# A change to a kernel

A Trainium2 kernel in raw Bass. Each change is traced through the code before it is run; then its result is given, and at the end why.

## The inputs

From the reference program:

~~~python
kernel_name = 'mk_sandwich_d1_jaxref_r8_5be1b3'
~~~

The reference program's inputs, by name, type and shape:

~~~text
L0_attn_hidden_states: float32 [2, 2048, 256]
L0_attn_ln_w: float32 [256]
L0_attn_ln_b: float32 [256]
L0_attn_W_in: float32 [256, 1288]
L0_attn_dt_bias: float32 [8]
L0_attn_A_log: float32 [8]
L0_attn_D: float32 [8]
L0_attn_norm_w: float32 [512]
L0_attn_W_out: float32 [512, 256]
L0_attn_fc1_w: float32 [256, 1024]
L0_attn_fc1_b: float32 [1024]
L0_attn_fc2_w: float32 [1024, 256]
L0_attn_fc2_b: float32 [256]
L0_ffn_gate_w: float32 [8, 256]
L0_ffn_w1: float32 [8, 176, 256]
L0_ffn_w2: float32 [8, 176, 256]
L0_ffn_w3: float32 [8, 256, 176]
L0_ffn_sw1: float32 [352, 256]
L0_ffn_sw2: float32 [352, 256]
L0_ffn_sw3: float32 [256, 352]
~~~

## The kernel

This version passes the check below. Parts that the changes do not touch are left out, as marked.

~~~python
from contextlib import ExitStack
import numpy as np
import concourse.bass as bass
from concourse import mybir
F32 = mybir.dt.float32
F32R = mybir.dt.float32r
BF16 = mybir.dt.bfloat16
I32 = mybir.dt.int32
U32 = mybir.dt.uint32
ALU = mybir.AluOpType
ACT = mybir.ActivationFunctionType
AX_X = mybir.AxisListType.X
P = 128
DM = 256
KD = DM // P
NH, HD, NG, JH = 8, 64, 2, 4
DI = NH * HD
XB = NG * HD
INTER = 1024
KF = INTER // P
CH = 4
TB = CH * P
NE, EI = 8, 176
EK = EI // 2
SI = 2 * EI
SM = -(-SI // P)
SL = SI - (SM - 1) * P
SH = 2 * SI + NE
XL, YL = 8, 8
KT1 = 16
# ... lines 31 to 41 left out
        self.eng, self.sem, self.per, self.base, self.n = eng, sem, per, 0, 0
# ... lines 43 to 53 left out
    def wait(self, carry=None):
# ... lines 55 to 58 left out
        assert self.n == self.per, self.n
def slot_tiles(tokens):
    most = (2 * tokens + NE * (P - 1)) // P
    return -(-most // 8) * 8
def build(nc, x, w_in, w_out, fc1, fc2, w12, w3, cst, rows, sel, out):
    NT = x.shape[0] // P
    NB = NT // CH
# ... lines 66 to 72 stand in the diff
        def sb(name, shape, dt=F32):
            return ctx.enter_context(nc.sbuf_tensor(name, shape, dt))
        def bank(name):
            return ctx.enter_context(nc.psum_tensor(name, [P, 512], F32))
        def sem(name):
            return ctx.enter_context(nc.semaphore(name))
        xa = sb("xa", [P, NT + CH, DM])
        cs = sb("cs", [P, NC_C])
        rw = sb("rw", [P, NC_R])
        nhalf = sb("nhalf", [P, CH])
        keep = sb("keep", [P, NB], I32)
        v = sb("v", [P, CH, DM])
        mvf_all = sb("mvf_all", [P, CH + NT + CH, 2])
        rsf_all = sb("rsf_all", [P, CH + NT + CH])
# ... lines 87 to 91 left out
        at = [2 * KD * sum(SPLIT[:q]) for q in range(len(SPLIT) + 1)]
        first_part = ctx.enter_context(ExitStack())
        def sa(name, shape, dt=F32):
            return first_part.enter_context(nc.sbuf_tensor(name, shape, dt))
        split_w = sa("split_w", [P, at[-1]], F32R)
        z_r, c_r, fc1_r = (split_w[:, at[q]:at[q + 1]].rearrange("p (a k n) -> p a k n", a=2, k=KD)
                           for q in range(len(SPLIT)))
        late = sa("late", [P, (KF + DI // P) * DM])
        fc2_s = late[:, 0:KF * DM].rearrange("p (k n) -> p k n", k=KF)
        wout_s = late[:, KF * DM:].rearrange("p (k n) -> p k n", k=DI // P)
        split_h = sa("split_h", [P, 2 * KD * TB], F32R)
        hr = split_h[:].rearrange("p (a k n) -> p a k n", a=2, k=KD)
        win_s = sa("win_s", [P, KD, XBD + P])
# ... lines 105 to 113 left out
        hsT = sa("hsT", [P, KD, TB])
        high = sa("high", [P, 1], I32)
        xbd = sa("xbd", [P, CH, XBD])
        cT = sa("cT", [P, JH, TB])
        bT = sa("bT", [P, TB])
        sz = sa("sz", [P, CH, DI])
        mid = sa("mid", [P, 2 * KF * TB])
        gT = mid[:, 0:KF * TB].rearrange("p (f t) -> p f t", f=KF)
        sel_f = gT[0:3 * NH, 0:NH * P // TB, :].rearrange("p k t -> p (k t)")
# ... lines 123 to 127 left out
        L = mid[:, KF * TB:].rearrange("p (h t) -> p h t", h=NH)
# ... lines 129 to 131 left out
        M = sa("M", [P, 2, NH, P])
        raw = mid[:, KF * TB:KF * TB + KD * sum(SPLIT)]
        made = mid[:, NH * P:NH * P + KD * (SPLIT[0] + SPLIT[1])]
        two = lambda ap: ap.rearrange("p (k n) -> p k n", k=KD)
        z_w, c_w, fc1_w = (two(raw[:, o:o + KD * n]) for o, n in (
            (0, DI), (KD * DI, DI - P), (KD * (2 * DI - P), INTER)))
        weight_splits = [(z_w, two(made[:, 0:KD * DI]), z_r), (c_w, two(made[:, KD * DI:]), c_r),
                         (fc1_w, two(M[:].rearrange("p a h t -> p (a h t)")), fc1_r)]
        hs_made = M[:, 0].rearrange("p h t -> p (h t)").rearrange("p (k n) -> p k n", k=KD)
        S = sa("S", [P, JH, P])
# ... lines 142 to 148 left out
        ub = sa("ub", [P, DM])
        o = sa("o", [P, DM])
        st3 = sa("st3", [P, 6])
        mv3 = sa("mv3", [P, 2])
        r3 = sa("r3", [P, 2])
        stf = sa("stf", [P, CH, 6])
# ... lines 155 to 162 stand in the diff
        eidf = sb("eidf", [P, SJ + 4])
        eid = sb("eid", [P, SJ + 4], I32)
        gidx = sb("gidx", [P, SJ], I32)
        sidx = sb("sidx", [P, SJ], I32)
        base = sb("base", [P, SJ])
        pcol = sb("pcol", [P, 3])
# ... lines 169 to 175 stand in the diff
        he_sh = sb("he_sh", [P, 4, TB])
        v2 = hs_sh[:].rearrange("p a t -> p (a t)").rearrange("p (c d) -> p c d", c=CH)
        vv = [v, v2]
        lgT = [he_sh[SL:SL + NE, q, :] for q in range(2)]
        hb = he_sh[:].rearrange("p a t -> p (a t)")
        xsT = hb[:, 0:2 * DM].rearrange("p (a k t) -> p a k t", a=2, k=KD)
# ... lines 182 to 193 stand in the diff
        posf = sr("posf", [P, 2, NT])
        pos = sr("pos", [P, 2, NT], I32)
        pj = sr("pj", [P, 2, 2 * NT], I32)
# ... lines 197 to 205 stand in the diff
        yl = sb("yl", [P, YL, 2 * DM])
        sl = sb("sl", [P, YL, DM])
        acc = sb("acc", [P, YL, DM])
        st5 = sb("st5", [P, YL, 6])
        mv5 = sb("mv5", [P, YL, 2])
        r5 = sb("r5", [P, 2, 4, 4])
        W = [bank(f"W{k}") for k in range(3)]
        X = [bank(f"X{k}") for k in range(2)]
        Y, I, O = bank("Y"), bank("I"), bank("O")
        OB = [W[0], O]
        YO = [O, Y]
        TT = [[X[1], X[0]], [W[1], W[0]]]
        GB = [W[2], Y]
        H1 = [W[0], W[2]]
        H2 = [W[1], X[0], X[1]]
        OUT = [O, Y]
# ... lines 222 to 228 stand in the diff
        mv_ready = sem("mv_ready")
        made_ready, lo_ready, hi_ready = sem("made_ready"), sem("lo_ready"), sem("hi_ready")
        carry = sem("carry")
        dve_st, pool_norm, rs1_ready, dx_ready = sem("dve_st"), sem("pool_norm"), sem("rs1_ready"), sem("dx_ready")
        vt_done, xb_done, ct_done, bt_done = sem("vt_done"), sem("xb_done"), sem("ct_done"), sem("bt_done")
        z_done, pt_done, cum_done, fc1_done = sem("z_done"), sem("pt_done"), sem("cum_done"), sem("fc1_done")
# ... lines 235 to 241 left out
        gelu_ready, scan_done, m_ready = sem("gelu_ready"), sem("scan_done"), sem("m_ready")
# ... lines 243 to 247 left out
        vf_ready, tr_done, fhi_ready, flo_ready = sem("vf_ready"), sem("tr_done"), sem("fhi_ready"), sem("flo_ready")
        g3_done, hs3_ready, lgt_ready, lg_done, lg_ready = (
            sem("g3_done"), sem("hs3_ready"), sem("lgt_ready"), sem("lg_done"), sem("lg_ready"))
# ... lines 251 to 257 left out
        h1_done, h2_done, sil_ready, hes_ready, w3_done, yst_ready, out_used = (
            sem("h1_done"), sem("h2_done"), sem("sil_ready"), sem("hes_ready"), sem("w3_done"),
# ... lines 260 to 267 left out
        mixed, mv_done, sc5_ready, nrm_ready, out_ready = (
            sem("mixed"), sem("mv_done"), sem("sc5_ready"),
            sem("nrm_ready"), sem("out_ready"))
        x_d = x.rearrange("(t p) d -> p t d", p=P)
        out_d = out.rearrange("(t p) d -> p t d", p=P)
        xn_d = xn_dram.rearrange("(t p) d -> p t d", p=P)
# ... lines 274 to 288 stand in the diff
            return 16 * sum(1 + from_store(r) for r in range(s % YL, s + 1, YL))
        block = ctx.enter_context(nc.Block())
        @block.sync
        def _(sp):
            sp.dma_start(cs[:], cst).then_inc(s_cs, 16)
            sp.dma_start(xa[:, 0:CH, :], x_d[:, 0:CH, :]).then_inc(s_x, 16)
            sp.wait_ge(s_x, 16)
            with sp.Fori(1, NB) as i:
                sp.dma_start(xa[:, bass.ts(i, CH), :], x_d[:, bass.ts(i, CH), :]).then_inc(s_x, 16)
                sp.wait_ge(s_x, i * 16 + 16)
                sp.sem_inc(carry, 1)
            sp.dma_start(xa[:, NT:NT + CH, :], x_d[:, 0:CH, :]).then_inc(s_x, 16)
            sp.wait_ge(fc1_done, NB * KF)
# ... lines 302 to 331 stand in the diff
                sp.wait_ge(landed, 16 * (SJ // 4))
            for b in range(2):
                sp.wait_ge(s_ysd[b], 16 * HB)
            def load_late(s):
                t = late_tile(s)
                sp.dma_start(yl[:, s % YL, :], yr_d[:, t, :]).then_inc(s_yl[s % YL], 16)
                if from_store(s):
                    sp.dma_start(sl[:, s % YL, :], ys_d[:, t, :]).then_inc(s_yl[s % YL], 16)
            def store_late(s):
                t = late_tile(s)
                sp.wait_ge(out_ready, s + 1)
                sp.dma_start(out_d[:, t, :], xa[:, t, :]).then_inc(s_out, 16)
            LAG = 6
# ... lines 345 to 354 stand in the diff
                if s >= LAG:
                    store_late(s - LAG)
            for s in range(NT - LAG, NT):
                store_late(s)
            sp.wait_ge(s_out, 16 * NT)
        @block.tensor
        def _(pe):
# ... lines 362 to 384 left out
            def xbd_of(n, c):
                for k in range(KD):
                    mm = pe.matmul(X[c % 2][:, 0:XBD], hsT[:, k, c * P:(c + 1) * P],
                                   win_s[:, k, 0:XBD], start=(k == 0), stop=(k == KD - 1))
                mm.then_inc(xb_done, 1)
            def three(bk, pairs):
                for k, (a, a_lo, b, b_lo) in enumerate(pairs):
                    pe.matmul(bk[:, :], a, b, start=(k == 0), stop=False)
                    pe.matmul(bk[:, :], a_lo, b, start=False, stop=False)
                    mm = pe.matmul(bk[:, :], a, b_lo, start=False, stop=(k == KD - 1))
                return mm
            def by_weights(w, n):
                return [(w[:, 0, k, n], w[:, 1, k, n], hr[:, 0, k, :], hr[:, 1, k, :]) for k in range(KD)]
            def ct_of(n, j):
                if j > 0:
                    three(W[j % 3], by_weights(c_r, slice((j - 1) * P, j * P))).then_inc(ct_done, 1)
                    return
                for k in range(KD):
                    mm = pe.matmul(W[j % 3][:, :], win_s[:, k, XBD:XBD + P],
                                   hsT[:, k, :], start=(k == 0), stop=(k == KD - 1))
# ... lines 405 to 415 left out
            with pe.Fori(0, NB) as i:
# ... lines 417 to 429 left out
                for c in range(CH):
# ... lines 431 to 436 left out
                    t = slice(c * P, (c + 1) * P)
                    three(W[(c + 1) % 3], [(hr[:, 0, k, t], hr[:, 1, k, t], z_r[:, 0, k, :], z_r[:, 1, k, :])
                                           for k in range(KD)]).then_inc(z_done, 1)
# ... lines 440 to 451 left out
                for f in range(KF):
# ... lines 453 to 456 left out
                    three(W[(f + 2) % 3], by_weights(fc1_r, slice(f * P, (f + 1) * P))).then_inc(fc1_done, 1)
# ... lines 458 to 526 left out
            def turn_block(n):
                pe.wait_ge(vf_ready, 4 * n + 4)
                if n >= 2:
                    pe.wait_ge(flo_ready, 2 * (n - 1))
                for k in range(KD):
                    for c in range(CH):
                        mm = pe.transpose(TT[n % 2][k][:, c * P:(c + 1) * P], vv[n % 2][:, c, k * P:(k + 1) * P], ident)
                    mm.then_inc(tr_done, 1)
            def in_three(bk, q, cols):
                return three(bk, [(wsh[:, 0, k, cols], wsh[:, 1, k, cols], fr[q][:, 0, k, :], fr[q][:, 1, k, :]) for k in range(KD)])
            def third_part(n):
                pe.wait_ge(fhi_ready, 2 * n + 2)
                pe.wait_ge(flo_ready, 2 * n + 2)
                if n == 0:
                    pe.wait_ge(wsh_hi, 1)
                    pe.wait_ge(wsh_lo, 1)
# ... lines 543 to 549 stand in the diff
                    at_ = (n * CH + c) * NE
                    mm = pe.transpose(I[:, at_:at_ + NE], lgT[n % 2][:, c * P:(c + 1) * P], ident[SL:SL + NE, SL:SL + NE])
                mm.then_inc(lg_done, 1)
            turn_block(0)
            for n in range(NB):
                if n + 1 < NB:
                    turn_block(n + 1)
                third_part(n)
                if n >= 1:
                    logits(n - 1)
            logits(NB - 1)
            def halves(q, m):
                if q == 0 and m == 0:
# ... lines 563 to 577 stand in the diff
                pe.wait_ge(hes_ready, 3 * q + 3)
                if 1 <= q <= HB:
                    pe.wait_ge(yst_ready, 2 * q)
                if q > HB:
                    pe.wait_ge(out_used, 2 * (q - HB))
                for c in range(CH):
                    for m in range(SM):
                        mm = pe.matmul(OUT[c // 2][:, (c % 2) * DM:(c % 2 + 1) * DM],
                                       he_sh[0:rows_of(m), (3 * q + m) % 4, c * P:(c + 1) * P], w3_sh[0:rows_of(m), m, :],
                                       start=(m == 0), stop=(m == SM - 1))
                    if c % 2 == 1:
                        mm.then_inc(w3_done, 1)
            def ranks():
                pe.wait_ge(mm_ready, 1)
                pe.matmul(I[:, 0:NT * NE], cs[:, C_INCL:C_INCL + P], RT[7], start=True, stop=True).then_inc(rk_done, 1)
                pe.matmul(I[:, NT * NE:2 * NT * NE], cs[:, C_ONES:C_ONES + P], RT[7], start=True, stop=True).then_inc(rk_done, 1)
            def inverse(r):
# ... lines 595 to 597 left out
                for u in range(KT1):
                    mm = pe.matmul(I[:, 0:2 * SJ], one_s[:, r % 2, u, :], val_j[:, r % 2, u, :, :].rearrange("p a j -> p (a j)"),
                                   start=(r == 0 and u == 0), stop=(r == 2 * NT // KT1 - 1 and u == KT1 - 1))
                mm.then_inc(inv_done, 1)
            def turn_x(n, slot):
                for k in range(KD):
                    mm = pe.transpose(I[:, k * P:(k + 1) * P], xl[:, slot, k * P:(k + 1) * P], ident)
                mm.then_inc(xt_done, 1)
            halves(0, 0)
            halves(0, 1)
            halves(0, 2)
            halves(1, 0)
            ranks()
            down(0)
            halves(1, 1)
            halves(1, 2)
            halves(2, 0)
            down(1)
# ... lines 616 to 629 stand in the diff
                mm.then_inc(h12_done, 1)
            def turn(n, a):
                pe.wait_ge(he_ready, n)
                for k in range(2):
                    mm = pe.transpose(X[a][0:EK, k * P:(k + 1) * P], he[:, a, k * EK:(k + 1) * EK], ident)
                mm.then_inc(het_done, 1)
            def expert_of(n):
                return pe.value_load(eid[0:1, bass.ds(n, 1)], min_val=0, max_val=NE - 1)
            def eid_first(e, q):
                first(n, W[q % 2], xsT[:, q % 2], bass.ds(e * (2 * EI), 2 * EI), 2 * EI)
            pe.wait_ge(s_w12, 16)
# ... lines 641 to 650 left out
            pe.wait_ge(yst_ready, 2 * HB)
            held = [pe.alloc_register(f"expert{k}") for k in range(3)]
            def held_value(k):
                return pe.snap(held[k]).with_bounds(min_val=0, max_val=NE - 1)
            for k in range(3):
                pe.reg_load(held[k], eid[0:1, k:k + 1])
            with pe.Fori(0, SJ // 8) as j:
                es = {k: held_value(k) for k in range(3)}
                for q in range(8):
# ... lines 660 to 671 left out
                    for k in range(2):
                        mm = pe.matmul(YO[q % 2][:, 0:DM], heT[:, q % 2, k, :],
                                       w3_s[:, bass.ds(e * 2 + k, 1), :].rearrange("p s d -> p (s d)"),
                                       start=(k == 0), stop=(k == 1))
                    mm.then_inc(ry_done, 1)
                    pe.wait_ge(xt_ready, n + 4)
                    pe.wait_ge(he_ready, n + 2)
                    eid_first(e3, q + 3)
            pe.wait_ge(he_ready, SJ + 2)
# ... lines 681 to 689 stand in the diff
                halves(q, 1)
                halves(q, 2)
            down(NB - 1)
        @block.vector
        def _(dve):
            ch = Chain(dve, dve_step, 37)
# ... lines 696 to 727 left out
            dve.tensor_scalar(keep[:], cs[:, C_KEEP:C_KEEP + NB], -1.0, None, ALU.mult).then_inc(dve_init, 1)
# ... lines 729 to 741 left out
            def split(src, made, parts_, n):
                cols = src.shape[2]
                dve.tensor_tensor(made.bitcast(I32), src.bitcast(I32), high[:].unsqueeze(2).broadcast_to([P, KD, cols]),
# ... lines 745 to 756 left out
            with dve.Fori(0, NB) as i:
# ... lines 758 to 789 left out
                ptv = X[1][:, :].bitcast(BF16)[0:3 * NH, 0:TB].rearrange("p (c t) -> p c t", c=CH)
# ... lines 791 to 828 left out
                for c in range(CH):
# ... lines 830 to 840 left out
                    for g in range(NG):
                        q = slice(g * HD, (g + 1) * HD)
# ... lines 843 to 868 left out
            def normed(n):
                dve.wait_ge(rsf_ready, n + 2)
                if n >= 2:
                    dve.wait_ge(s_xn[n % 2], 16 * (n // 2))
                    dve.wait_ge(tr_done, 2 * (n - 1))
                for c in range(CH):
                    t = n * CH + c
# ... lines 876 to 887 stand in the diff
            dve.wait_ge(mvf_ready, NB + 1)
            normed(1)
            dve.wait_ge(wsh_hi, 1)
            dve.tensor_tensor(wsh[:, 1], w12_sh[:], wsh[:, 0].bitcast(F32), ALU.subtract).then_inc(wsh_lo, 1)
            low(0)
            for n in range(2, NB):
                normed(n)
                low(n - 1)
            low(NB - 1)
            iota = cs[:, C_IOTA:C_IOTA + P]
            rc = Chain(dve, dve_step, 0)
            rc.start(NB * ch.per)
# ... lines 900 to 903 left out
            rc.mark(dve.tensor_scalar(base[:], iota[:, 0:SJ], float(P), pcol[:, 0:1], ALU.mult, ALU.add))
# ... lines 905 to 907 left out
                rc.mark(dve.tensor_scalar(val_b[:, 1, k, :], iota[:, 0:NT], 0.0, pcol[:, 1 + k:2 + k], ALU.mult, ALU.add))
            rc.wait()
            def gate_sh(q, m):
                dve.wait_ge(h2_done, 3 * q + m + 1)
                u = 3 * q + m
                if m < SM - 1:
# ... lines 914 to 920 stand in the diff
            dve.wait_ge(lg_ready, 1)
            link = rc.link
            te = lambda ap: ap.rearrange("p (t e) -> p t e", e=NE)
            by_t = lambda ap: ap.unsqueeze(2).broadcast_to([P, NT, NE])
            first8 = cs[:, C_FIRST:C_FIRST + NE].unsqueeze(1).broadcast_to([P, NT, NE])
            LG, PR, EQ, KY, OH0, OH1, PM, MM = RT
            TOT, INC, RST, OFF, POSA = RC
            et = lambda ap: ap.rearrange("p (e t) -> p e t", e=NE)
# ... lines 929 to 946 left out
            gate_sh(0, 0)
# ... lines 948 to 950 left out
            gate_sh(0, 1)
            gate_sh(0, 2)
            gate_sh(1, 0)
            dve.wait_ge(rk_done, 2)
            link(dve.tensor_copy(et(TOT), I[:, NT * NE:2 * NT * NE].rearrange("p (t e) -> p e t", e=NE)))
# ... lines 956 to 958 left out
            g1 = grid[:, 0:NE * KT].rearrange("p (e k) -> p e k", e=NE)
            link(dve.tensor_tensor(g1, cnt.unsqueeze(2).broadcast_to([P, NE, KT]),
                                   iota[:, 0:KT].unsqueeze(1).broadcast_to([P, NE, KT]), ALU.is_gt))
# ... lines 962 to 966 left out
            link(dve.tensor_tensor(et(OFF), et(OFF), cnt.unsqueeze(2).broadcast_to([P, NE, NT]), ALU.add))
            link(dve.tensor_tensor(te(POSA), te(I[:, 0:NT * NE]), OFF.rearrange("p (e t) -> p t e", e=NE), ALU.add))
# ... lines 969 to 976 left out
            def one_hots(r):
                u = slice(r * KT1, (r + 1) * KT1)
                if r >= 2:
                    dve.wait_ge(inv_done, r - 1)
                dve.tensor_tensor(one_s[:, r % 2], pjb[:, 0, u].unsqueeze(2).broadcast_to([P, KT1, P]),
                                  iota_b[:].unsqueeze(1).broadcast_to([P, KT1, P]), ALU.is_equal).then_inc(ones_ready, 1)
                dve.tensor_tensor(one_j[:, r % 2], pjb[:, 1, u].unsqueeze(2).broadcast_to([P, KT1, SJ]),
                                  iota_b[:, 0:SJ].unsqueeze(1).broadcast_to([P, KT1, SJ]), ALU.is_equal).then_inc(onej_ready, 1)
                dve.wait_ge(onej_ready, r + 1)
                dve.tensor_tensor(val_j[:, r % 2, :, 0, :], one_j[:, r % 2],
                                  val_b[:, 0].rearrange("p k t -> p (k t)")[:, u].unsqueeze(2).broadcast_to([P, KT1, SJ]),
                                  ALU.mult).then_inc(vala_ready, 1)
            gate_sh(1, 1)
            gate_sh(1, 2)
            one_hots(0)
# ... lines 992 to 1002 stand in the diff
            rc.link(dve.tensor_tensor(dst[:, 2, :], dst[:, 0, :], I[:, SJ:2 * SJ], ALU.add))
            rc.link(dve.tensor_copy(dsi[:, 0, :], dst[:, 2, :]))
            rc.link(dve.tensor_scalar(dsi[:, 1, :], dsi[:, 0, :], 1, None, ALU.logical_shift_right))
            dve.tensor_scalar(gidx[:], dsi[:, 1, :], float(TOK - 1), None, ALU.min).then_inc(gidx_ready, 1)
# ... lines 1007 to 1013 stand in the diff
            link(dve.memset(eidf[:, SJ:], 0.0))
            link(dve.tensor_reduce(eidf[:, 0:SJ], gj, AX_X, ALU.add))
            link(dve.tensor_scalar(eidf[:, 0:SJ], eidf[:, 0:SJ], NE - 1.0, None, ALU.min))
            dve.tensor_copy(eid[:], eidf[:]).then_inc(eid_ready, 1)
            def gate(a, n):
                dve.wait_ge(silu_ready, n)
                dve.tensor_tensor(he[:, a, :], hs_[:, a, :], W[a][:, EI:2 * EI], ALU.mult).then_inc(he_ready, 1)
# ... lines 1021 to 1032 left out
            with dve.Fori(1, SJ // 4) as j:
                four_tiles(j, True)
            def mix(u):
                pair = (2 * u, 2 * u + 1)
                for s in pair:
                    k, t, i = s % YL, late_tile(s), late(s)
                    dve.wait_ge(s_yl[k], loads_landed(s))
                    if s >= YL:
                        dve.wait_ge(out_ready, s - YL + 1)
                    if from_store(s):
                        rc.mark(dve.scalar_tensor_tensor(acc[:, k, :], yl[:, k, 0:DM], cw[:, 0, t:t + 1], sl[:, k, :], ALU.mult, ALU.add))
                    else:
                        c = i % CH
                        dve.wait_ge(w3_done, 2 * (i // CH) + c // 2 + 1)
                        ins = dve.scalar_tensor_tensor(acc[:, k, :], yl[:, k, 0:DM], cw[:, 0, t:t + 1],
                                                       OUT[c // 2][:, (c % 2) * DM:(c % 2 + 1) * DM], ALU.mult, ALU.add)
                        if c % 2 == 1:
                            ins.then_inc(out_used, 1)
                            dve.wait_ge(out_used, 2 * (i // CH - HB) + c // 2 + 1)
                        else:
                            rc.mark(ins)
                rc.wait()
                for s in pair:
                    k, t = s % YL, late_tile(s)
                    dve.scalar_tensor_tensor(acc[:, k, :], yl[:, k, DM:], cw[:, 1, t:t + 1], acc[:, k, :],
                                             ALU.mult, ALU.add).then_inc(mixed, 1)
                for s in pair:
                    dve.wait_ge(mixed, s + 1)
                    rc.mark(dve.bn_stats(st5[:, s % YL, :], acc[:, s % YL, :]))
# ... lines 1062 to 1091 stand in the diff
            win_d = w_in.rearrange("(k p) n -> p k n", p=P)
            act.dma_start(z_w, win_d[:, :, 0:DI]).then_inc(s_win, 16)
            act.dma_start(win_s[:], win_d[:, :, DI:DI + XBD + P]).then_inc(s_win, 16)
            act.dma_start(c_w, win_d[:, :, DI + XBD + P:]).then_inc(s_win, 16)
            act.dma_start(rw[:], rows.broadcast_to([P, NC_R])).then_inc(s_rw, 16)
            act.dma_start(sel_f, sel).then_inc(s_sel, 16)
            act.dma_start(fc1_w, fc1.rearrange("(k p) n -> p k n", p=P)).then_inc(s_fc1, 16)
# ... lines 1099 to 1109 left out
            def take_high(made, dst, n):
                act.wait_ge(lo_ready, n + 1)
                act.activation(dst, made, ACT.Copy).then_inc(hi_ready, 1)
# ... lines 1113 to 1116 left out
            with act.Fori(0, NB) as i:
# ... lines 1118 to 1122 left out
                act.activation(cT[:, 2, :], W[2][:, :], ACT.Copy).then_inc(ct2_ready, 1)
# ... lines 1124 to 1126 left out
                act.activation(bT[:], X[0][:, :], ACT.Copy).then_inc(bt_ready, 1)
# ... lines 1128 to 1132 left out
                for g in range(NG):
                    q = slice(g * HD, (g + 1) * HD)
# ... lines 1135 to 1140 left out
                def take_y(c):
                    act.wait_ge(yt_done, i * 4 + c + 1)
                    bk = X[0] if c < 3 else W[2]
                    for k in range(DI // P):
                        ins = act.activation(ynT[:, k, :], bk[:, k * P:(k + 1) * P], ACT.Copy, scale=nrw[:, k:k + 1])
                    ins.then_inc(ynt_ready, 1)
                for c in range(CH):
# ... lines 1148 to 1150 left out
                    act.activation(ygn[:], yg[:], ACT.Square, accum_out=rr[:, 0:1]).then_inc(ssq_ready, 1)
                    if c == CH - 1:
                        take_hs(i + 1, 0)
                        take_hs(i + 1, 1)
                    act.wait_ge(rr_ready, i * 4 + c + 1)
                    act.activation(ygn[:], yg[:], ACT.Copy, scale=rr[:, 3:4]).then_inc(ygn_ready, 1)
# ... lines 1157 to 1168 stand in the diff
                if n >= 2:
                    act.wait_ge(lg_done, n - 1)
                act.activation(lgT[n % 2], GB[n % 2][SL:SL + NE, :], ACT.Copy).then_inc(lgt_ready, 1)
            act.wait_ge(s_wsh, 80)
            act.wait_ge(vf_ready, CH)
            act.activation(wsh[:, 0], w12_sh[:], ACT.Copy).then_inc(wsh_hi, 1)
            high_of(0)
            for n in range(NB):
                if n + 1 < NB:
                    high_of(n + 1)
                take_third(n)
            act.wait_ge(mx_ready, 1)
            act.activation(RT[2], RT[6], ACT.Exp).then_inc(ex_ready, 1)
            def silu_sh(q, m):
# ... lines 1183 to 1189 stand in the diff
            def store_sh(q):
                for b in range(2):
                    act.wait_ge(w3_done, 2 * q + b + 1)
                    if q >= 1:
                        act.wait_ge(s_ysd[b], 16 * q)
                    act.activation(yst[:, b, :], OUT[b][:, :], ACT.Copy).then_inc(yst_ready, 1)
            silu_sh(0, 0)
            silu_sh(0, 1)
            silu_sh(1, 0)
            store_sh(0)
            silu_sh(1, 1)
            silu_sh(2, 0)
            store_sh(1)
            silu_sh(2, 1)
# ... lines 1204 to 1209 stand in the diff
            def take_h(a, n):
                act.wait_ge(het_done, n)
                act.activation(heT[:, a].rearrange("p k t -> p (k t)"), X[a][0:EK, 0:2 * P],
                               ACT.Copy).then_inc(het_ready, 1)
            def take_x(a, n):
# ... lines 1215 to 1221 stand in the diff
            take_x(0, 3)
            take_h(0, 1)
            with act.Fori(0, SJ // 4) as j:
                for q in range(4):
                    n = j * 4 + q
                    silu(q % 2, n + 3)
                    take_x((q + 1) % 2, n + 4)
                    take_h((q + 1) % 2, n + 2)
            def norm_four(g):
                act.wait_ge(sc5_ready, g + 1)
                for u in range(CH):
# ... lines 1233 to 1252 stand in the diff
            pc = Chain(pool, pool_step, CH * 3)
            pool.memset(nhalf[:], -0.5).then_inc(pool_init, 1)
            pool.wait_ge(pool_init, 1)
            def rsqrt(link, dst, tmp, var, width=1):
                link(pool.tensor_scalar(tmp, var, EPS, 1.0, ALU.add, ALU.mult))
                return pool.tensor_tensor(dst, tmp, nhalf[:, 0:width], ALU.pow)
# ... lines 1259 to 1279 left out
            with pool.Fori(0, NB) as i:
# ... lines 1281 to 1326 left out
            pn.start(NB * pn.per + PN)
            second_scales(NB, pn.link)
            def times_row(r):
                u = slice(r * KT1, (r + 1) * KT1)
# ... lines 1331 to 1333 left out
                pool.tensor_tensor(val_j[:, r % 2, :, 1, :], one_j[:, r % 2],
                                   val_b[:, 1].rearrange("p k t -> p (k t)")[:, u].unsqueeze(2).broadcast_to([P, KT1, SJ]),
                                   ALU.mult).then_inc(valb_ready, 1)
            for r in range(2 * NT // KT1):
                times_row(r)
            def column(table, n):
                return bass.IndirectOffsetOnAxis(ap=table[:, n:n + 1].bitcast(U32), axis=0)
# ... lines 1341 to 1348 stand in the diff
            for n in range(SJ):
                if n + XL < SJ + 3:
                    pool.wait_ge(xt_done, n + 1)
                    gather(n + XL)
                pool.wait_ge(y_used, n + 3)
                pool.indirect_dma_start(yr_dram, column(sidx, n), ob[:, n % 4, :], None).then_inc(s_sc[n % 4], 16)
            e5 = Chain(pool, pool_step, 0)
            e5.start(NB * pc.per)
# ... lines 1357 to 1373 left out
def kernel(**inputs):
# ... lines 1375 to 1385 left out
    s1 = f("sw1").reshape(2, EI, DM)
    s2 = f("sw2").reshape(2, EI, DM)
    gates = [s1[0], s2[0], f("gate_w"), s1[1], s2[1]]
    for e in range(NE):
        gates += [f("w1")[e], f("w2")[e]]
    w12 = np.ascontiguousarray(np.concatenate(gates, 0).T)
    w3 = np.concatenate([f("sw3").T, f("w3").transpose(0, 2, 1).reshape(NE * EI, DM)], 0)
    cols = np.concatenate([g("ln_w").reshape(KD, P).T, g("ln_b").reshape(KD, P).T,
# ... lines 1394 to 1396 left out
    e8 = np.arange(NE)
    iota = np.broadcast_to(np.concatenate([r, NE - e8])[None], (P, P + NE))
    per_seq = xs.shape[1] // TB
# ... lines 1400 to 1405 left out
    arrays = {"x": xs.reshape(-1, DM), "w_in": w_in, "w_out": g("W_out"), "fc1": g("fc1_w"), "fc2": g("fc2_w"),
              "w12": w12, "w3": w3, "cst": cst, "rows": rows, "sel": sel.reshape(3 * NH, NH * P)}
    arrays = {k: np.ascontiguousarray(v) for k, v in arrays.items()}
    nc = _bacc.Bacc("TRN2", target_bir_lowering=False, num_devices=1)
    args = [nc.dram_tensor(n, v.shape, mybir.dt.from_np(v.dtype), kind="ExternalInput").ap() for n, v in arrays.items()]
    out = nc.dram_tensor("out", arrays["x"].shape, F32, kind="ExternalOutput").ap()
# ... lines 1412 to 1414 left out
~~~

## The check

Each version is built for the chip and then run in the instruction-level simulator with its race detector on. The run must end, and the outputs must be finite and agree with the reference within bounds. A version can fail by a data race, a semaphore race, a deadlock, NaN or inf, wrong values, a read of memory that it has not written, or a refusal by the build. The simulator fills memory that was never written with NaN and refuses most reads of bytes that still belong to an earlier tile.

## Change 1, to the kernel above

~~~diff
--- before.py
+++ after.py
@@ -66,7 +66,6 @@
     SJ = slot_tiles(x.shape[0])
     TOK = x.shape[0]
     xn_dram = nc.dram_tensor("normed_x", (TOK, DM), F32, kind="Internal").ap()
-    fr_dram = nc.dram_tensor("turned_x", (NB, P, 2 * KD * TB), F32, kind="Internal").ap()
     yr_dram = nc.dram_tensor("routed_y", (2 * TOK + SJ * P, DM), F32, kind="Internal").ap()
     ys_dram = nc.dram_tensor("shared_y", (TOK, DM), F32, kind="Internal").ap()
     with ExitStack() as ctx:
@@ -155,8 +154,9 @@
         mvg = sa("mvg", [P, CH, 2])
         nf = sa("nf", [P, 2, CH])
         first_part.close()
-        w12_s = sb("w12_s", [P, KD, NE * 2 * EI])
-        w12_sh = sb("w12_sh", [P, KD, SH])
+        with nc.sbuf_tensor("w12_sh", [P, KD, SH], F32) as w12_sh:
+            pass
+        yst = sb("yst", [P, 2, 2 * DM])
         rsm = sb("rsm", [P, 4, NT])
         cw = sb("cw", [P, 2, NT])
         tl = sb("tl", [P, 5, NE])
@@ -169,7 +169,6 @@
         before_late = sb("before_late", [P, 24])
         w3_s = sb("w3_s", [EK, 2 * NE, DM])
         w3_sh = sb("w3_sh", [P, SM, DM])
-        fr = [sb(f"fr{q}", [P, 2 * KD * TB], F32R)[:].rearrange("p (a k n) -> p a k n", a=2, k=KD) for q in range(2)]
         wsh = sb("wsh", [P, 2 * KD * SH], F32R)[:].rearrange("p (a k n) -> p a k n", a=2, k=KD)
         hs3 = sb("hs3", [SL, NB, TB])
         hs_sh = sb("hs_sh", [P, 2, TB])
@@ -182,12 +181,23 @@
         heT = hb[0:EK, 2 * DM:4 * DM].rearrange("p (a k t) -> p a k t", a=2, k=2)
         hs_ = hb[:, 4 * DM:4 * DM + 2 * EI].rearrange("p (a n) -> p a n", a=2)
         he = hb[:, 4 * DM + 2 * EI:4 * DM + 4 * EI].rearrange("p (a n) -> p a n", a=2)
+        HB = 5
+        halved = ctx.enter_context(ExitStack())
+        def turned(scope, n):
+            return scope.enter_context(nc.sbuf_tensor(f"fr{n}", [P, 2 * KD * TB], F32R))[:].rearrange("p (a k n) -> p a k n", a=2, k=KD)
+        fr = {n: turned(ctx, n) for n in range(HB, NB)}
+        for n in (1, 2, 3, 4, 0):
+            fr[n] = turned(halved, n)
+        halved.close()
+        w12_s = sb("w12_s", [P, KD, NE * 2 * EI])
         xl = sb("xl", [P, XL, DM])
         ob = sb("ob", [P, 4, DM])
-        yst = sb("yst", [P, 2, 2 * DM])
         second_part = ctx.enter_context(ExitStack())
         def sr(name, shape, dt=F32):
             return second_part.enter_context(nc.sbuf_tensor(name, shape, dt))
+        one_s = sr("one_s", [P, 2, KT1, P], BF16)
+        one_j = sr("one_j", [P, 2, KT1, SJ], BF16)
+        val_j = sr("val_j", [P, 2, KT1, 2, SJ], BF16)
         RT = [sr(f"RT{q}", [P, NT * NE])[:] for q in range(8)]
         RC = [sr(f"RC{q}", [P, NT * NE])[:] for q in range(5)]
         grid = sr("grid", [P, SJ * NE])[:]
@@ -197,9 +207,6 @@
         pjb = sr("pjb", [P, 2, 2 * NT], BF16)
         iota_b = sr("iota_b", [P, P], BF16)
         val_b = sr("val_b", [P, 2, 2, NT], BF16)
-        one_s = sr("one_s", [P, 2, KT1, P], BF16)
-        one_j = sr("one_j", [P, 2, KT1, SJ], BF16)
-        val_j = sr("val_j", [P, 2, KT1, 2, SJ], BF16)
         dst = sr("dst", [P, 4, SJ])
         dsi = sr("dsi", [P, 2, SJ], I32)
         second_part.close()
@@ -222,7 +229,7 @@
         s_x, s_cs, s_rw, s_sel, s_win = sem("s_x"), sem("s_cs"), sem("s_rw"), sem("s_sel"), sem("s_win")
         s_fc1, s_fc2, s_wout, s_w12, s_w3 = sem("s_fc1"), sem("s_fc2"), sem("s_wout"), sem("s_w12"), sem("s_w3")
         s_wsh = sem("s_wsh")
-        s_xn, s_fsp, s_frl = ([sem(f"{n}{b}") for b in range(2)] for n in ("s_xn", "s_fsp", "s_frl"))
+        s_xn = [sem(f"s_xn{b}") for b in range(2)]
         s_out = sem("s_out")
         dve_step, pool_step = sem("dve_step"), sem("pool_step")
         consts_ready, aneg_ready, dve_init, pool_init = sem("consts_ready"), sem("aneg_ready"), sem("dve_init"), sem("pool_init")
@@ -274,15 +281,13 @@
         ys_d = ys_dram.rearrange("(t p) d -> p t d", p=P)
         yr_d = yr_dram[0:2 * TOK, :].rearrange("(t p k) d -> p t (k d)", p=P, k=2)
         W2O = SI + NE
-        ORDER = [NB - 2, NB - 1] + list(range(NB - 2))
-        HB = NB // 2
         def rows_of(m):
             return P if m < SM - 1 else SL
-        SEQ = [0, 1, 2, 3, 8, 9, 4, 10, 11, 5, 12, 13, 6, 7, 14, 15]
+        SEQ = [0, 1, 2, 10, 11, 3, 12, 13, 4, 5, 14, 15, 6, 7, 8, 9]
         def late(s):
             return 2 * SEQ[s // 2] + s % 2
         def late_tile(s):
-            return ORDER[late(s) // CH] * CH + late(s) % CH
+            return late(s)
         def from_store(s):
             return late(s) < HB * CH
         def loads_landed(s):
@@ -302,30 +307,20 @@
             w12_d = w12.rearrange("(k p) n -> p k n", p=P)
             for to, at_, n in ((0, 0, EI), (EI, 2 * EI + NE, EI), (2 * EI, 2 * EI, NE), (W2O, EI, EI), (W2O + EI, W2O + EI, EI)):
                 sp.dma_start(w12_sh[:, :, to:to + n], w12_d[:, :, at_:at_ + n]).then_inc(s_wsh, 16)
-            sp.dma_start(w12_s[:], w12_d[:, :, SH:]).then_inc(s_w12, 16)
             sp.wait_ge(vf_ready, CH)
             sp.wait_ge(hi_ready, NB + WEIGHT_SPLITS + 1)
             sp.dma_start(w3_sh[:, 0:SM - 1, :], w3[0:(SM - 1) * P, :].rearrange("(k p) n -> p k n", p=P)).then_inc(s_w3, 16)
             sp.dma_start(w3_sh[0:SL, SM - 1, :], w3[(SM - 1) * P:SI, :]).then_inc(s_w3, 16)
-            sp.dma_start(w3_s[:], w3[SI:, :].rearrange("(k p) n -> p k n", p=EK)).then_inc(s_w3, 16)
-            def spill(n):
-                sp.wait_ge(fhi_ready, 2 * n + 2)
-                sp.wait_ge(flo_ready, 2 * n + 2)
-                sp.dma_start(fr_dram[n], fr[n % 2].rearrange("p a k n -> p (a k n)").bitcast(F32)).then_inc(s_fsp[n % 2], 16)
             for n in range(NB):
                 sp.wait_ge(vf_ready, 4 * n + 4)
                 sp.dma_start(xn_d[:, n * CH:(n + 1) * CH, :], vv[n % 2][:]).then_inc(s_xn[n % 2], 16)
-                if 1 <= n < NB - 1:
-                    spill(n - 1)
-            def reload(q):
-                n = ORDER[q]
-                sp.wait_ge(h2_done, 3 * (q - 2) + 3)
-                sp.wait_ge(s_fsp[n % 2], 16 * (n // 2 + 1))
-                sp.dma_start(fr[q % 2].rearrange("p a k n -> p (a k n)").bitcast(F32), fr_dram[n]).then_inc(s_frl[q % 2], 16)
+            sp.dma_start(w3_s[:], w3[SI:, :].rearrange("(k p) n -> p k n", p=EK)).then_inc(s_w3, 16)
             for q in range(HB):
-                reload(q + 2)
+                if q == 3:
+                    sp.wait_ge(h2_done, 3 * 4)
+                    sp.dma_start(w12_s[:], w12_d[:, :, SH:]).then_inc(s_w12, 16)
                 for b in range(2):
-                    t = ORDER[q] * CH + 2 * b
+                    t = q * CH + 2 * b
                     sp.wait_ge(yst_ready, 2 * q + b + 1)
                     sp.dma_start(ys_d[:, t:t + 2, :], yst[:, b, :].rearrange("p (c d) -> p c d", c=2)).then_inc(s_ysd[b], 16)
             for landed in s_sc:
@@ -345,10 +340,6 @@
             for s in range(YL):
                 load_late(s)
             for s in range(NT):
-                if s == 0:
-                    reload(NB - 2)
-                if s == 2 * HB:
-                    reload(NB - 1)
                 if s + YL < NT:
                     sp.wait_ge(mixed, s + 1)
                     load_late(s + YL)
@@ -543,7 +534,7 @@
                 if n >= 2:
                     pe.wait_ge(hs3_ready, n - 1)
                     pe.wait_ge(lgt_ready, n - 1)
-                in_three(GB[n % 2][0:SL + NE, :], n % 2, slice((SM - 1) * P, SI + NE)).then_inc(g3_done, 1)
+                in_three(GB[n % 2][0:SL + NE, :], n, slice((SM - 1) * P, SI + NE)).then_inc(g3_done, 1)
             def logits(n):
                 pe.wait_ge(lgt_ready, n + 1)
                 for c in range(CH):
@@ -563,15 +554,13 @@
                     pe.wait_ge(flo_ready, 2 * NB)
                     pe.wait_ge(hs3_ready, NB)
                     pe.wait_ge(lgt_ready, NB)
-                if q >= 2 and m == 0:
-                    pe.wait_ge(s_frl[q % 2], 16 * (q // 2))
                 if m < SM - 1:
                     if q >= 1:
                         pe.wait_ge(sil_ready, 2 * (q - 1) + m + 1)
-                    in_three(H1[m][:, :], q % 2, slice(m * P, (m + 1) * P)).then_inc(h1_done, 1)
+                    in_three(H1[m][:, :], q, slice(m * P, (m + 1) * P)).then_inc(h1_done, 1)
                 if q >= 1:
                     pe.wait_ge(hes_ready, 3 * (q - 1) + m + 1)
-                in_three(H2[m][0:rows_of(m), :], q % 2, slice(W2O + m * P, W2O + m * P + rows_of(m))).then_inc(h2_done, 1)
+                in_three(H2[m][0:rows_of(m), :], q, slice(W2O + m * P, W2O + m * P + rows_of(m))).then_inc(h2_done, 1)
             def down(q):
                 if q == 0:
                     pe.wait_ge(s_w3, 48)
@@ -616,14 +605,18 @@
             inverse(0)
             halves(2, 1)
             halves(2, 2)
+            halves(3, 0)
             inverse(1)
-            halves(3, 0)
             down(2)
+            halves(3, 1)
+            halves(3, 2)
             inverse(2)
-            halves(3, 1)
+            halves(4, 0)
+            down(3)
+            halves(4, 1)
+            halves(4, 2)
             inverse(3)
-            halves(3, 2)
-            down(3)
+            down(4)
             def first(n, bk, xT, cols, w):
                 for k in range(KD):
                     mm = pe.matmul(bk[:, 0:w], xT[:, k, :], w12_s[:, k, cols], start=(k == 0), stop=(k == KD - 1))
@@ -681,9 +674,8 @@
             pe.wait_ge(het_ready, SJ + 1)
             pe.wait_ge(y_used, SJ + 2)
             pe.wait_ge(silu_ready, SJ + 2)
-            halves(4, 0)
-            halves(4, 1)
-            halves(4, 2)
+            for m in range(SM):
+                halves(HB, m)
             for q in range(HB + 1, NB):
                 halves(q, 0)
                 down(q - 1)
@@ -876,12 +868,9 @@
                     dve.tensor_scalar(vv[n % 2][:, c, :], xa[:, t, :], mvf[:, t, 0:1], rsf[:, bass.ds(t, 1)],
                                       ALU.subtract, ALU.mult).then_inc(vf_ready, 1)
             def low(n):
-                if n >= 2:
-                    dve.wait_ge(g3_done, n - 1)
-                    dve.wait_ge(s_fsp[n % 2], 16 * (n // 2))
                 for k in range(KD):
                     dve.wait_ge(fhi_ready, 2 * n + k + 1)
-                    dve.tensor_tensor(fr[n % 2][:, 1, k, :], TT[n % 2][k][:, :], fr[n % 2][:, 0, k, :].bitcast(F32),
+                    dve.tensor_tensor(fr[n][:, 1, k, :], TT[n % 2][k][:, :], fr[n][:, 0, k, :].bitcast(F32),
                                       ALU.subtract).then_inc(flo_ready, 1)
             normed(0)
             second_stats(NB)
@@ -914,7 +903,7 @@
                     dve.wait_ge(sil_ready, 2 * q + m + 1)
                 if u >= 4:
                     dve.wait_ge(w3_done, 2 * ((u - 4) // 3 + 1))
-                half = hs_sh[:, m, :] if m < SM - 1 else hs3[:, ORDER[q], :]
+                half = hs_sh[:, m, :] if m < SM - 1 else hs3[:, q, :]
                 dve.tensor_tensor(he_sh[0:rows_of(m), u % 4, :], half, H2[m][0:rows_of(m), :], ALU.mult).then_inc(hes_ready, 1)
             dve.wait_ge(lg_done, NB)
             dve.tensor_copy(RT[0], I[:, 0:NT * NE]).then_inc(lg_ready, 1)
@@ -992,11 +981,14 @@
             gate_sh(2, 0)
             one_hots(1)
             gate_sh(2, 1)
-            one_hots(2)
             gate_sh(2, 2)
             gate_sh(3, 0)
+            one_hots(2)
+            gate_sh(3, 1)
+            gate_sh(3, 2)
             one_hots(3)
-            gate_sh(3, 1)
+            gate_sh(4, 0)
+            gate_sh(4, 1)
             dve.wait_ge(inv_done, 2 * NT // KT1)
             rc.mark(dve.tensor_scalar(dst[:, 0, :], I[:, 0:SJ], -2.0 * P, 2.0 * TOK, ALU.mult, ALU.add))
             rc.link(dve.tensor_scalar(dst[:, 1, :], I[:, 0:SJ], 0.0, None, ALU.is_equal))
@@ -1007,7 +999,7 @@
             rc.link(dve.tensor_scalar(dst[:, 3, :], base[:], -1.0, None, ALU.add))
             rc.link(dve.tensor_tensor(dst[:, 1, :], dst[:, 1, :], dst[:, 3, :], ALU.mult))
             dve.tensor_tensor(sidx[:], dst[:, 2, :], dst[:, 1, :], ALU.add).then_inc(sidx_ready, 1)
-            gate_sh(3, 2)
+            gate_sh(4, 2)
             gj = grid.rearrange("p (j e) -> p j e", e=NE)
             link(dve.tensor_tensor(gj, ends.unsqueeze(1).broadcast_to([P, SJ, NE]),
                                    iota[:, 0:SJ].unsqueeze(2).broadcast_to([P, SJ, NE]), ALU.is_le))
@@ -1062,30 +1054,24 @@
                 rc.wait()
                 for s in pair:
                     dve.bn_aggr(mv5[:, s % YL, :], st5[:, s % YL, :]).then_inc(mv_done, 1)
-            gate_sh(HB, 0)
+            gate_sh(5, 0)
             mix(0)
-            gate_sh(HB, 1)
-            gate_sh(HB, 2)
+            gate_sh(5, 1)
+            gate_sh(5, 2)
             mix(1)
-            gate_sh(5, 0)
+            gate_sh(6, 0)
             mix(2)
             mix(3)
             mix(4)
-            gate_sh(5, 1)
-            gate_sh(5, 2)
+            gate_sh(6, 1)
+            gate_sh(6, 2)
             mix(5)
-            gate_sh(6, 0)
+            gate_sh(7, 0)
             mix(6)
             mix(7)
-            gate_sh(6, 1)
-            gate_sh(6, 2)
-            mix(8)
-            gate_sh(7, 0)
-            mix(9)
-            mix(10)
             gate_sh(7, 1)
             gate_sh(7, 2)
-            for u in range(11, NT // 2):
+            for u in range(8, NT // 2):
                 mix(u)
         @block.scalar
         def _(act):
@@ -1157,12 +1143,9 @@
                 take_y(CH - 1)
                 take_high(hs_made, hr[:, 0], i + WEIGHT_SPLITS + 1)
             def high_of(n):
-                if n >= 2:
-                    act.wait_ge(g3_done, n - 1)
-                    act.wait_ge(s_fsp[n % 2], 16 * (n // 2))
                 for k in range(KD):
                     act.wait_ge(tr_done, 2 * n + k + 1)
-                    act.activation(fr[n % 2][:, 0, k, :], TT[n % 2][k][:, :], ACT.Copy).then_inc(fhi_ready, 1)
+                    act.activation(fr[n][:, 0, k, :], TT[n % 2][k][:, :], ACT.Copy).then_inc(fhi_ready, 1)
             def take_third(n):
                 act.wait_ge(g3_done, n + 1)
                 act.activation(hs3[:, n, :], GB[n % 2][0:SL, :], ACT.Silu).then_inc(hs3_ready, 1)
@@ -1183,7 +1166,7 @@
                 act.wait_ge(h1_done, 2 * q + m + 1)
                 if q == 0 and m == 0:
                     for stored in s_xn:
-                        act.wait_ge(stored, 16 * HB)
+                        act.wait_ge(stored, 16 * (NB // 2))
                 if q >= 1:
                     act.wait_ge(hes_ready, 3 * (q - 1) + m + 1)
                 act.activation(hs_sh[:, m, :], H1[m][:, :], ACT.Silu).then_inc(sil_ready, 1)
@@ -1204,6 +1187,9 @@
             silu_sh(3, 0)
             store_sh(2)
             silu_sh(3, 1)
+            silu_sh(4, 0)
+            store_sh(3)
+            silu_sh(4, 1)
             def silu(a, n):
                 act.wait_ge(h12_done, n)
                 act.activation(hs_[:, a, :], W[a][:, 0:EI], ACT.Silu).then_inc(silu_ready, 1)
@@ -1215,7 +1201,7 @@
                 act.wait_ge(xt_done, n)
                 act.activation(xsT[:, a].rearrange("p k t -> p (k t)"), I[:, 0:DM], ACT.Copy).then_inc(xt_ready, 1)
             take_x(0, 1)
-            store_sh(3)
+            store_sh(HB - 1)
             silu(0, 1)
             take_x(1, 2)
             silu(1, 2)
@@ -1233,20 +1219,16 @@
                     s = g * CH + u
                     act.activation(acc[:, s % YL, :], acc[:, s % YL, :], ACT.Identity, bias=r5[:, g % 2, 2, u:u + 1],
                                    scale=r5[:, g % 2, 1, u:u + 1]).then_inc(nrm_ready, 1)
-            silu_sh(4, 0)
-            silu_sh(4, 1)
             silu_sh(5, 0)
+            silu_sh(5, 1)
+            silu_sh(6, 0)
             norm_four(0)
-            silu_sh(5, 1)
+            silu_sh(6, 1)
             norm_four(1)
-            silu_sh(6, 0)
+            silu_sh(7, 0)
             norm_four(2)
-            silu_sh(6, 1)
-            norm_four(3)
-            silu_sh(7, 0)
-            norm_four(4)
             silu_sh(7, 1)
-            for g in range(5, NT // CH):
+            for g in range(3, NT // CH):
                 norm_four(g)
         @block.gpsimd
         def _(pool):
@@ -1341,8 +1323,9 @@
             def gather(n):
                 pool.indirect_dma_start(xl[:, n % XL, :], None, xn_dram, column(gidx, min(n, SJ - 1))).then_inc(s_g[n % XL], 16)
             for stored in s_xn:
-                pool.wait_ge(stored, 16 * HB)
+                pool.wait_ge(stored, 16 * (NB // 2))
             pool.wait_ge(gidx_ready, 1)
+            pool.wait_ge(h2_done, 3 * HB)
             for n in range(XL):
                 gather(n)
             pool.wait_ge(sidx_ready, 1)
~~~

### Trace

1. Hunks in order.
 - `fr_dram` goes.
 - `w12_sh` is allocated and freed at once. `yst` follows it, and `w12_s` moves later.
 - The two-slot `fr` becomes eight tensors: 5..7 kept, 1,2,3,4,0 in `halved`, which is closed. `w12_s`, `xl`, `ob` lie over those.
 - `one_s`, `one_j`, `val_j` come first in `second_part`.
 - `s_fsp`, `s_frl` go. `HB` is 5, `ORDER` goes, `SEQ` is new.
 - SP: spills and reloads go, `w3_s` loads later, and `w12_s` loads at q = 3 behind `h2_done` 12.
 - PE: `fr` is indexed by block; halves(3..4), down and inverse are reordered.
 - DVE: the `low` waits go; gates, one_hots and mixes are reordered, and `hs3` is indexed by q.
 - ACT: the `high_of` waits go; silu, store and norm are reordered.
 - Pool: `h2_done` 15 is waited for before the gathers.

2. Sizes. `SEQ` has 16 pairs, so NT = 32, NB = 8, TOK = 4096. SJ = (8192+1016)//128 = 71, rounded up to 72. SM = 3, SL = 96, SH = 712. Offsets run in bytes from the start of `first_part`, with small roundings ignored.
 - `w12_sh` 0..5696, freed; `yst` 0..4096; the small tables reach about 6.6K.
 - `w3_s` to 23.0K, `w3_sh` to 26.1K, `wsh` to 37.5K, `hs3` to 53.9K, `hs_sh` to 58.0K, `he_sh` to 66.1K.
 - fr5..7 to 90.7K; fr1 to 98.9K; fr2 to 107.1K; fr3 to 115.3K; fr4 to 123.5K; fr0 to 131.7K.
 - After the close: `w12_s` 90.7..113.2K, `xl` to 121.4K, `ob` to 125.5K, `one_s` to 133.7K, then `one_j`, `val_j`, `RT`.

3. Does `w12_sh` meet live bytes of `z_r`? `split_w` is 30720 bytes, and SP waits `fc1_done, NB * KF` first. PE issues z before fc1, and the Trainium skill's TensorE page states that matmuls complete in program order. Closed for PE readers. The tables over `w12_sh`: `yst` is written after `w3_done`. That needs halves, which need `wsh_lo`, the last read of `w12_sh`. `eid` and `gidx` are later still. The printed code does not show every writer of `rsm`, `cw`, `tl`; their use belongs to routing.

4. `wsh` now reaches past 30720 into `fc2_s`. ACT writes it after `act.wait_ge(vf_ready, CH)`, and `normed(0)` comes after DVE's block loop. The loop's fc2 consumer is left out. `hs3` lies over `wout_s` and `hr`, among others, and `g3_done` puts PE's reads behind.

5. Does fr0 meet something alive at the end of `first_part`? ACT writes fr0 after `tr_done`, while DVE may still run `second_stats(NB)`, and `stf`, `mvg`, `nf` are `sa` tensors near that end. The known sizes put them at 126.3K plus the hidden tensors of lines 105-113, 123-131 and 142-148. Above roughly 5.4K of those, `stf` lies past fr0. The deciding lines are left out, so this stays open. fr1 and above wait for `normed(1)`, behind `mvf_ready, NB + 1`.

6. Does `w12_s` overwrite a live fr? It covers fr1, fr2 and part of fr3. `sp.wait_ge(h2_done, 3 * 4)` is the end of halves(3,2). `xl` covers the rest of fr3 and part of fr4: `pool.wait_ge(h2_done, 3 * HB)` is 15, the end of halves(4,2). `ob` covers fr4 and fr0 and is filled only after routed matmuls. `one_s` covers fr0: `one_hots(0)` follows `gate_sh(1, 2)`, which waited `h2_done` 6, and fr0 is last read at 3. `RT`, written before that, begins near 147.6K, beyond fr0. That explains the reorder.

7. The removed `g3_done` and `s_fsp` waits guarded reuse of fr slots. With eight tensors none is reused. The PSUM side keeps its guard: `turn_block(n)` waits `flo_ready, 2 * (n - 1)` before overwriting `TT[n % 2]`, and GB reuse waits `hs3_ready` and `lgt_ready`.

8. `w3_s` loads after eight normed stores. PE `down(0)` waits `s_w3, 48`, and nothing in `normed(n)` depends on down(0), so no cycle.

9. First phase by hand.
 - DVE gate(3,0), then one_hots(2) waits `inv_done` 1: inverse(0), long issued.
 - gate(3,1), u = 10, waits `w3_done` 6: down(2), before halves(3,1) on PE. down(2) needs `hes_ready` 9 and `yst_ready` 4, both earlier.
 - one_hots(3) waits `inv_done` 2; inverse(1) follows halves(3,0).
 - gate(4,0), u = 12, waits 6. gate(4,1), u = 13, waits 8: down(3), ahead of halves(4,1).
 - DVE waits `inv_done` 4 before gate(4,2); inverse(3) follows halves(4,2), whose `hes_ready` is 12. Then down(4) needs 15.
 - ACT store_sh(3) waits `s_ysd` 48, from the SP stores of q = 0..2, ahead of SP's wait for 12. store_sh(4) waits 64, met by q = 3.

10. down(4) reads `he_sh` slots 12, 13, 14 mod 4 = 0, 1, 2, and `take_x(0, 1)` writes slot 0 as `xsT`, now before store_sh(4). It waits `xt_done` 1. PE's printed order puts down(4) before the definitions and `pe.wait_ge(s_w12, 16)`; the first turn_x calls are in lines left out after it. The transpose then completes behind down(4).

11. Tail. gate(5,0), u = 15, is slot 3, where `he` ends. PE waited `he_ready` SJ+2, `het_ready` SJ+1, `silu_ready` SJ+2 before halves(5,0). gate(5,1) waits `w3_done` 10. gate(6,0), u = 18, waits 10, and halves(6,0) precedes down(5). mix(3) is tiles 20, 21: `w3_done` 11 from down(5), which needs `hes_ready` 18. mix(4) makes `out_used` 2, which down(6) waits for. gate(7,0) needs 12; mix(6) needs 13; mix(7) makes 4 for down(7). mix(10) and mix(11) are tiles 28..31.

12. ACT in the tail: silu(6,0) needs `hes_ready` 16; norm_four(0) needs mixes 0, 1. mix(4), s = 8, needs `out_ready` 1 from group 0. silu(6,1) needs `h1_done` 14, behind down(5). norm_four(1) needs mix(3), and mix(6) needs `out_ready` 5. norm_four(2) needs mix(5), before silu(7,1). No cycle. `late_tile(s) = late(s)` matches natural block order in `hs3`, `ys_d` and `OUT`. `SEQ` is a permutation of 0..15. Stores per half: five, matching `16 * HB`.

13. Space. The peak of `second_part` goes from about 164.2K to 166.7K, some 2.5K more. The fixed part holds `xa` 36864 and `v` 4096, with `cs`, `rw` and lines 87-91 of unprinted width. The total cannot be formed, so a refusal stays possible.

14. Weighing: every semaphore count and order that can be read agrees. What remains is fr0 over hidden tail tensors (a race) and the unformed space total. The riskiest readable access is the load of `w12_s` over fr1..fr3, closed by `sp.wait_ge(h2_done, 3 * 4)`. The forecast is a pass.

Verdict before the run: it passes the check (chance of passing: 70 in 100).

### Result

The version passed the check. It also gave the right result on a Trainium2 chip.

## Why change 1 passed

A near version failed with a data race:

~~~text
RaceCondition: Single-core race (core 0)
WRITE(M) without proper synchronization with prior op WRITE(w12_sh) that updates s_wsh to 32, but this WRITE only waited on s_wsh >= 0. The prior op is SDMA packets on HWDGE queue of SP (qSPDynamicHW) engines 0,1,2,3,4,5,6,7,8,9,10,11,12,13,14,15 (#11 on engine 0).
Prior Instruction I-84 :  SP DMACopy out=[dt.float32@w12_sh_set+176:[[1424, 128], [712, 2], [1, 176]]] in=[dt.float32@w12_set+360:[[3528, 128], [451584, 2], [1, 176]]] queue=qSPDynamicHW mode=Copy oob_is_err=True cce_op=AluOpType.bypass single_packet=False ant_dge_precooked=True  update:S[s_wsh]+=16
[cut]
~~~

From that version to this one:

~~~diff
--- before.py
+++ after.py
@@ -155,4 +155,7 @@
         nf = sa("nf", [P, 2, CH])
         first_part.close()
+        with nc.sbuf_tensor("w12_sh", [P, KD, SH], F32) as w12_sh:
+            pass
+        yst = sb("yst", [P, 2, 2 * DM])
         rsm = sb("rsm", [P, 4, NT])
         cw = sb("cw", [P, 2, NT])
@@ -179,5 +182,4 @@
         hs_ = hb[:, 4 * DM:4 * DM + 2 * EI].rearrange("p (a n) -> p a n", a=2)
         he = hb[:, 4 * DM + 2 * EI:4 * DM + 4 * EI].rearrange("p (a n) -> p a n", a=2)
-        yst = sb("yst", [P, 2, 2 * DM])
         HB = 5
         halved = ctx.enter_context(ExitStack())
@@ -187,5 +189,4 @@
         for n in (1, 2, 3, 4, 0):
             fr[n] = turned(halved, n)
-        w12_sh = halved.enter_context(nc.sbuf_tensor("w12_sh", [P, KD, SH], F32))
         halved.close()
         w12_s = sb("w12_s", [P, KD, NE * 2 * EI])
~~~

The riskiest spot is the scratch load of `w12_sh`, issued while the first phase may still be finishing. Here `w12_sh` sits at the start of the freed `first_part`: 2 × 712 × 4 = 5696 bytes, inside `z_r` (2 × 2 × 512 × 4 = 8192 bytes). SP waits `sp.wait_ge(fc1_done, NB * KF)` before loading. PE issues each block's `z_r` matmuls before its `fc1_r` matmuls, and the TensorE skill page says matmuls complete in program order, so the last read of `z_r` is over.

The near version placed `w12_sh` behind fr0 in `halved`, at about 131.7K to 137.4K. The message names `WRITE(M)` against the SP load I-84, with "only waited on s_wsh >= 0": those bytes belonged to `M`, which is still written after the fc1 matmuls that release SP. The `fc1_done` wait covers PE's reads of `z_r` and `fc1_r`, not `M`. The move is therefore what removes the race. The deciding rule comes from the message: a write needs a wait ordering it with the earlier DMA write to the same bytes.

`yst`, now over the same early bytes, is written only after `w3_done`, which lies behind `wsh_lo`, the last read of `w12_sh`. The reused fr bytes under `w12_s` and `xl` are held by `sp.wait_ge(h2_done, 3 * 4)` and `pool.wait_ge(h2_done, 3 * HB)`.

The trace in hindsight. The forecast was right. Step 3 decided it: `w12_sh` lies over `z_r`, whose readers end before `fc1_done` is full. Step 6 closes the other reuse. Step 14 ranks the `w12_s` load as riskiest, while the near run shows the placement of `w12_sh` was the sharper risk. Steps 3, 4, 5, 10 and 13 rest partly on left-out lines. The near message helps step 5: `M` overlaps bytes from about 131.7K, and `stf` is allocated after `M`, so it lies past fr0, which ends there. The pass settles the space doubt of step 13, and the chip gave the right result too.

To carry over. When a buffer is laid over freed memory, identify the old tensor under its exact bytes and check that the load's wait covers that tensor's last accesses on every engine; a wait that frees matmul weights does not free a scratch tensor still being written.
